# Finer-grained waits on split weights in the layer-0 QKV projection and the layer-1 compress stage, with a start flag added to the three-pass matmul helper

A Trainium2 kernel in raw Bass, reviewed for correctness before it was run.

## The reference

~~~python
import numpy as np
import jax
import jax.numpy as jnp
def _softmax(x, axis=-1):
    return jax.nn.softmax(x, axis=axis)
def _gelu(x):
    return jax.nn.gelu(x, approximate=True)
def _silu(x):
    return jax.nn.silu(x)
def _sigmoid(x):
    return jax.nn.sigmoid(x)
def _layernorm(x, axis=-1, eps=1e-05):
    m = jnp.mean(x, axis=axis, keepdims=True)
    v = jnp.var(x, axis=axis, keepdims=True)
    return (x - m) / jnp.sqrt(v + eps)
def _scatter_add(tgt, idx, src, axis=0):
    return tgt.at[idx].add(src)
def _segment_sum(src, seg, n):
    return jax.ops.segment_sum(src, seg, n)
kernel_name = 'mk_sandwich_d2_jaxref_r8_458bab'
def setup_inputs(seed: int=0):
    np.random.seed(seed)
    _w = jnp.asarray
    def _L0_attn_setup():
        import jax, jax.numpy as jnp
        import numpy as np
        HEADS = 32
        key = jax.random.key(seed)
        ks = jax.random.split(key, 5)
        H = 512
        B, S = (2, 256)
        w_scale = 1.0 / np.sqrt(H)
        return {'x': jax.random.normal(ks[0], (B, S, H), dtype=jnp.float32), 'attn_qkvw': jax.random.normal(ks[1], (H, 3 * H), dtype=jnp.float32) * w_scale, 'attn_qkvb': jax.random.normal(ks[2], (3 * H,), dtype=jnp.float32) * 0.02, 'attn_ow': jax.random.normal(ks[3], (H, H), dtype=jnp.float32) * w_scale, 'attn_ob': jax.random.normal(ks[4], (H,), dtype=jnp.float32) * 0.02}
    _L0_attn_in = _L0_attn_setup()
    def _L0_ffn_setup():
        import jax, jax.numpy as jnp
        import numpy as np
        _TRIPLES = [(1, 2, 3), (1, 4, 5), (1, 7, 6), (2, 4, 6), (2, 5, 7), (3, 4, 7), (3, 6, 5)]
        def _oct_struct():
            S = np.zeros((8, 8, 8), np.float32)
            S[0, 0, 0] = 1.0
            for i in range(1, 8):
                S[0, i, i] = 1.0
                S[i, 0, i] = 1.0
                S[i, i, 0] = -1.0
            for a, b, c in _TRIPLES:
                for x, y, z in ((a, b, c), (b, c, a), (c, a, b)):
                    S[x, y, z] = 1.0
                    S[y, x, z] = -1.0
            return jnp.asarray(S)
        S_OCT = _oct_struct()
        N_EMBD = 512
        HIDDEN = 1366
        def ternary_dequant(W):
            scale = jnp.mean(jnp.abs(W))
            Wq = scale * jnp.clip(jnp.round(W / scale), -1.0, 1.0)
            return W + jax.lax.stop_gradient(Wq - W)
        def oct_ternary_linear(xp, W):
            Wq = ternary_dequant(W)
            M = jnp.einsum('jik,jod->koid', S_OCT, Wq)
            return jnp.einsum('...id,koid->...ko', xp, M)
        key = jax.random.key(seed)
        k1, k2, k3, k4 = jax.random.split(key, 4)
        B, T = (2, 256)
        d8, h8 = (N_EMBD // 8, HIDDEN // 8)
        std_in = 1.0 / np.sqrt(N_EMBD)
        std_h = 1.0 / np.sqrt(HIDDEN)
        return {'x': jax.random.normal(k1, (B, T, N_EMBD), jnp.float32), 'w_gate': jax.random.normal(k2, (8, h8, d8), jnp.float32) * std_in, 'w_up': jax.random.normal(k3, (8, h8, d8), jnp.float32) * std_in, 'w_down': jax.random.normal(k4, (8, d8, h8), jnp.float32) * std_h}
    _L0_ffn_in = _L0_ffn_setup()
    def _L1_attn_setup():
        import jax, jax.numpy as jnp
        import numpy as np
        B, S, HID = (1, 256, 512)
        H, HK, D = (32, 8, 128)
        L = D // 4
        key = jax.random.key(seed)
        ks = jax.random.split(key, 7)
        s = 0.02
        return {'hidden_states': jax.random.normal(ks[0], (B, S, HID), jnp.float32), 'Wq': jax.random.normal(ks[1], (H * D, HID), jnp.float32) * s, 'Wk_down': jax.random.normal(ks[2], (HK * L, HID), jnp.float32) * s, 'Wv_down': jax.random.normal(ks[3], (HK * L, HID), jnp.float32) * s, 'Wk_up': jax.random.normal(ks[4], (HK * D, HK * L), jnp.float32) * s, 'Wv_up': jax.random.normal(ks[5], (HK * D, HK * L), jnp.float32) * s, 'Wo': jax.random.normal(ks[6], (HID, H * D), jnp.float32) * s}
    _L1_attn_in = _L1_attn_setup()
    def _L1_ffn_setup():
        import jax, jax.numpy as jnp
        import numpy as np
        B, S, D, O, R, E = (4, 256, 512, 512, 16, 8)
        SCALING = 32.0 / 16.0
        key = jax.random.key(seed)
        ks = jax.random.split(key, 7)
        x = jax.random.normal(ks[0], (B, S, D), dtype=jnp.float32)
        W_base = jax.random.normal(ks[1], (O, D), dtype=jnp.float32) * 0.02
        b_base = jnp.zeros((O,), dtype=jnp.float32)
        A_w = jax.random.normal(ks[2], (R, D), dtype=jnp.float32) * 0.02
        B_w = jax.random.normal(ks[3], (O, R), dtype=jnp.float32) * 0.02
        router_w = jax.random.normal(ks[4], (E, D), dtype=jnp.float32) * 0.02
        cores = jax.random.normal(ks[5], (E, R, R), dtype=jnp.float32)
        return {'x': x, 'W_base': W_base, 'b_base': b_base, 'A_w': A_w, 'B_w': B_w, 'router_w': router_w, 'cores': cores}
    _L1_ffn_in = _L1_ffn_setup()
    _d = {'L0_attn_x': _L0_attn_in['x'], 'L0_attn_attn_qkvw': _L0_attn_in['attn_qkvw'], 'L0_attn_attn_qkvb': _L0_attn_in['attn_qkvb'], 'L0_attn_attn_ow': _L0_attn_in['attn_ow'], 'L0_attn_attn_ob': _L0_attn_in['attn_ob'], 'L0_ffn_w_gate': _L0_ffn_in['w_gate'], 'L0_ffn_w_up': _L0_ffn_in['w_up'], 'L0_ffn_w_down': _L0_ffn_in['w_down'], 'L1_attn_Wq': _L1_attn_in['Wq'], 'L1_attn_Wk_down': _L1_attn_in['Wk_down'], 'L1_attn_Wv_down': _L1_attn_in['Wv_down'], 'L1_attn_Wk_up': _L1_attn_in['Wk_up'], 'L1_attn_Wv_up': _L1_attn_in['Wv_up'], 'L1_attn_Wo': _L1_attn_in['Wo'], 'L1_ffn_W_base': _L1_ffn_in['W_base'], 'L1_ffn_b_base': _L1_ffn_in['b_base'], 'L1_ffn_A_w': _L1_ffn_in['A_w'], 'L1_ffn_B_w': _L1_ffn_in['B_w'], 'L1_ffn_router_w': _L1_ffn_in['router_w'], 'L1_ffn_cores': _L1_ffn_in['cores']}
    _x0 = _d['L0_attn_x']
    _d['L0_attn_x'] = jax.random.normal(jax.random.fold_in(jax.random.key(seed), 1), (2, 512, 512), dtype=_x0.dtype)
    del _x0
    return _d
def reference(L0_attn_x, L0_attn_attn_qkvw, L0_attn_attn_qkvb, L0_attn_attn_ow, L0_attn_attn_ob, L0_ffn_w_gate, L0_ffn_w_up, L0_ffn_w_down, L1_attn_Wq, L1_attn_Wk_down, L1_attn_Wv_down, L1_attn_Wk_up, L1_attn_Wv_up, L1_attn_Wo, L1_ffn_W_base, L1_ffn_b_base, L1_ffn_A_w, L1_ffn_B_w, L1_ffn_router_w, L1_ffn_cores):
    def _L0_attn_ref(x, attn_qkvw, attn_qkvb, attn_ow, attn_ob):
        import jax, jax.numpy as jnp
        import numpy as np
        HEADS = 32
        B, S, H = x.shape
        hd = H // HEADS
        scale = 1.0 / np.sqrt(hd)
        qkv = x @ attn_qkvw + attn_qkvb
        qkv = qkv.reshape(B, S, 3, HEADS, hd)
        q = jnp.transpose(qkv[:, :, 0], (0, 2, 1, 3))
        k = jnp.transpose(qkv[:, :, 1], (0, 2, 1, 3))
        v = jnp.transpose(qkv[:, :, 2], (0, 2, 1, 3))
        scores = jnp.einsum('bhqd,bhkd->bhqk', q, k) * scale
        probs = jax.nn.softmax(scores, axis=-1)
        ctx = jnp.einsum('bhqk,bhkd->bhqd', probs, v)
        ctx = jnp.transpose(ctx, (0, 2, 1, 3)).reshape(B, S, H)
        return ctx @ attn_ow + attn_ob
    def _L0_ffn_ref(x, w_gate, w_up, w_down):
        import jax, jax.numpy as jnp
        import numpy as np
        _TRIPLES = [(1, 2, 3), (1, 4, 5), (1, 7, 6), (2, 4, 6), (2, 5, 7), (3, 4, 7), (3, 6, 5)]
        def _oct_struct():
            S = np.zeros((8, 8, 8), np.float32)
            S[0, 0, 0] = 1.0
            for i in range(1, 8):
                S[0, i, i] = 1.0
                S[i, 0, i] = 1.0
                S[i, i, 0] = -1.0
            for a, b, c in _TRIPLES:
                for x, y, z in ((a, b, c), (b, c, a), (c, a, b)):
                    S[x, y, z] = 1.0
                    S[y, x, z] = -1.0
            return jnp.asarray(S)
        S_OCT = _oct_struct()
        N_EMBD = 512
        HIDDEN = 1366
        def ternary_dequant(W):
            scale = jnp.mean(jnp.abs(W))
            Wq = scale * jnp.clip(jnp.round(W / scale), -1.0, 1.0)
            return W + jax.lax.stop_gradient(Wq - W)
        def oct_ternary_linear(xp, W):
            Wq = ternary_dequant(W)
            M = jnp.einsum('jik,jod->koid', S_OCT, Wq)
            return jnp.einsum('...id,koid->...ko', xp, M)
        B, T, D = x.shape
        xp = x.reshape(B, T, 8, D // 8)
        gate = oct_ternary_linear(xp, w_gate).reshape(B, T, -1)
        up = oct_ternary_linear(xp, w_up).reshape(B, T, -1)
        h = jax.nn.silu(gate) * up
        hp = h.reshape(B, T, 8, h.shape[-1] // 8)
        out = oct_ternary_linear(hp, w_down).reshape(B, T, D)
        return out
    def _L1_attn_ref(hidden_states, Wq, Wk_down, Wv_down, Wk_up, Wv_up, Wo):
        import jax, jax.numpy as jnp
        import numpy as np
        B, S, HID = (1, 256, 512)
        H, HK, D = (32, 8, 128)
        L = D // 4
        b, s, _ = hidden_states.shape
        q = (hidden_states @ Wq.T).reshape(b, s, H, D).transpose(0, 2, 1, 3)
        kc = (hidden_states @ Wk_down.T).reshape(b, s, HK, L).transpose(0, 2, 1, 3)
        vc = (hidden_states @ Wv_down.T).reshape(b, s, HK, L).transpose(0, 2, 1, 3)
        lat = jnp.concatenate([kc, vc], axis=-1).reshape(b, s, HK * 2 * L)
        k_cmp, v_cmp = jnp.split(lat, 2, axis=-1)
        k = (k_cmp @ Wk_up.T).reshape(b, s, HK, D).transpose(0, 2, 1, 3)
        v = (v_cmp @ Wv_up.T).reshape(b, s, HK, D).transpose(0, 2, 1, 3)
        n_rep = H // HK
        k = jnp.repeat(k, n_rep, axis=1)
        v = jnp.repeat(v, n_rep, axis=1)
        scale = 1.0 / jnp.sqrt(jnp.asarray(D, hidden_states.dtype))
        scores = jnp.einsum('bhqd,bhkd->bhqk', q, k) * scale
        causal = jnp.tril(jnp.ones((s, s), dtype=bool))
        scores = jnp.where(causal, scores, jnp.asarray(-1000000000.0, scores.dtype))
        attn = jax.nn.softmax(scores, axis=-1)
        out = jnp.einsum('bhqk,bhkd->bhqd', attn, v)
        out = out.transpose(0, 2, 1, 3).reshape(b, s, H * D)
        return out @ Wo.T
    def _L1_ffn_ref(x, W_base, b_base, A_w, B_w, router_w, cores):
        import jax, jax.numpy as jnp
        import numpy as np
        B, S, D, O, R, E = (4, 256, 512, 512, 16, 8)
        SCALING = 32.0 / 16.0
        result = jnp.einsum('bsd,od->bso', x, W_base) + b_base
        ax = jnp.einsum('bsd,rd->bsr', x, A_w)
        probs = jax.nn.softmax(jnp.einsum('bsd,ed->bse', x, router_w), axis=-1)
        per_expert = jnp.einsum('bsr,erq->bseq', ax, cores)
        mixed = jnp.einsum('bseq,bse->bsq', per_expert, probs)
        result = result + jnp.einsum('bsr,or->bso', mixed, B_w) * SCALING
        return result
    x = L0_attn_x
    x = x + _layernorm(_L0_attn_ref(_layernorm(x, axis=-1), L0_attn_attn_qkvw, L0_attn_attn_qkvb, L0_attn_attn_ow, L0_attn_attn_ob), axis=-1)
    x = x + _layernorm(_L0_ffn_ref(_layernorm(x, axis=-1), L0_ffn_w_gate, L0_ffn_w_up, L0_ffn_w_down), axis=-1)
    x = x + _layernorm(_L1_attn_ref(_layernorm(x, axis=-1), L1_attn_Wq, L1_attn_Wk_down, L1_attn_Wv_down, L1_attn_Wk_up, L1_attn_Wv_up, L1_attn_Wo), axis=-1)
    x = x + _layernorm(_L1_ffn_ref(_layernorm(x, axis=-1), L1_ffn_W_base, L1_ffn_b_base, L1_ffn_A_w, L1_ffn_B_w, L1_ffn_router_w, L1_ffn_cores), axis=-1)
    return x
_drawn_inputs = setup_inputs
def setup_inputs(seed=0):
    import zlib
    import numpy as np
    out = dict(_drawn_inputs(seed))
    spreads = {'L1_ffn_b_base': (0.0, 0.1)}
    factors = {'L1_attn_Wq': 3.485, 'L1_attn_Wk_up': 3.429}
    for name, (base, spread) in spreads.items():
        noise = np.random.default_rng([zlib.crc32(name.encode()), seed]).standard_normal(out[name].shape)
        drawn = base * np.exp(spread * noise) if base else spread * noise
        out[name] = jnp.asarray(drawn.astype(out[name].dtype))
    for name, factor in factors.items():
        out[name] = (out[name] * factor).astype(out[name].dtype)
    return out
~~~

## The kernel before

This version passed the check below.

Parts that the change does not touch are left out, as marked.

~~~python
from contextlib import ExitStack
import concourse.bass as bass
from concourse import mybir
F32 = mybir.dt.float32
F32R = mybir.dt.float32r
ACT = mybir.ActivationFunctionType
ALU = mybir.AluOpType
AX_X = mybir.AxisListType.X
P = 128
B, S, D = 2, 512, 512
TOK = B * S
NT = TOK // P
QT = S // P
KC = D // P
EPS = 1e-5
H0, HD0 = 32, 16
HPC = P // HD0
O8 = 8
DI = D // O8
DH = 1366 // O8
MAIN = P
REM = DH - MAIN
NHC = O8 + O8 // 2
GATE_AT, UP_AT, DOWN_AT, REM_AT, ABOVE_AT = (n * DH * O8 if n < 3 else 2 * DH * O8 + (n - 2) * D for n in range(5))
TERN = ABOVE_AT + DH * O8
H1, HK, D1 = 32, 8, 128
LAT = D1 // 4
REP = H1 // HK
NLAT = HK * LAT
LC = NLAT // P
R, E = 16, 8
LORA_SCALE = 32.0 / 16.0
TRIPLES = [(1, 2, 3), (1, 4, 5), (1, 7, 6), (2, 4, 6), (2, 5, 7), (3, 4, 7), (3, 6, 5)]
MASKED = -1.0e30
# ... lines 35 to 48 left out
OCT = octonion_table()
def settle(eng):
    eng.nop(nofuse=True)
def program(nc, a, out, stop="all"):
    with ExitStack() as whole:
        bank = [whole.enter_context(nc.psum_tensor(f"bank{i}", [P, 512], F32)) for i in range(8)]
        def sems(stack, names):
            got = [nc.alloc_semaphore(n) for n in names.split()]
# ... lines 57 to 61 left out
        def sb(stack, name, shape, dt=F32):
            return stack.enter_context(nc.sbuf_tensor(name, shape, dt))
# ... lines 64 to 67 left out
        x_mid = nc.dram_tensor("x_mid", (TOK, D), F32, kind="Internal").ap()
# ... lines 69 to 99 left out
def dump(nc, st, sems, out, what):
    (s,) = sems(st, "dumped")
    with nc.Block() as block:
        @block.sync
        def _(sp):
            dst = out.rearrange("(t p) h -> p t h", p=P)
            src = what if len(what.shape) == 3 else what.rearrange("p (t h) -> p t h", t=NT)
            sp.dma_start(dst, src).then_inc(s, 16)
            sp.wait_ge(s, 16)
def project_qkv(nc, st, sb, sems, bank, a, ident, neghalf, spare, ctx0, xT_hi, xT_lo, qk, v0):
# ... lines 110 to 130 left out
    NM = 2 * KC
    with nc.Block() as block:
        @block.sync
        def _(sp):
            for b, loaded in enumerate((x_in, x2_in)):
                sp.dma_start(x_res[:, b * QT:(b + 1) * QT, :], x_v[:, b * QT:(b + 1) * QT, :]).then_inc(loaded, 16)
            for n in range(3):
                sp.dma_start(raw[n], w_v[:, :, n * D:(n + 1) * D]).then_inc(w_sems[n], 16)
            sp.dma_start(bias[:, :], a["qkvb_cols"]).then_inc(small_in, 16)
            sp.dma_start(v_bias[:, :], a["qkvb"][2 * D:3 * D].rearrange("(a n) -> a n", a=1).to_broadcast([P, D])
                         ).then_inc(small_in, 16)
        @block.gpsimd
        def _(pool):
# ... lines 144 to 149 left out
            for b in range(B):
                of = slice(b * QT, (b + 1) * QT)
                pool.wait_ge(eps_added, b + 1)
                pool.tensor_tensor(rstd[:, of], veps[:, of], half[:, :], ALU.pow).then_inc(rstd_ok, 1)
            for n in (1, 2):
                pool.wait_ge(w_hi_ok, n + 1)
                pool.tensor_tensor(w_lo[:, :, n * D:(n + 1) * D], raw[n], w_hi[:, :, n * D:(n + 1) * D].bitcast(F32),
                                   ALU.subtract).then_inc(wk_lo_ok, 1)
        @block.scalar
        def _(act):
            nc.scalar.preload_act_table(ACT.Exp)
            def high_weights(n):
                act.wait_ge(w_sems[n], 16)
                act.activation(w_hi[:, :, n * D:(n + 1) * D], raw[n], ACT.Copy,
                               scale=scale if n == 0 else 1.0).then_inc(w_hi_ok, 1)
            def high(t):
                act.wait_ge(turned, t + 1)
                act.activation(xT_hi[:, :, t * P:(t + 1) * P], bank[t % 2][:, :].rearrange("p (c q) -> p c q", c=KC),
                               ACT.Copy).then_inc(xT_hi_ok, 1)
            def out(b, m):
                j = b * NM + m
                act.wait_ge(proj, j + 1)
                dst = qk[:, 1 if m < KC else 2, m % KC, b * S:(b + 1) * S]
                act.activation(dst, bank[2 + j % 4][:, :], ACT.Identity,
                               bias=bias_q[:, m:m + 1] if m < KC else bias[:, m:m + 1]).then_inc(out_hi, 1)
            for t in range(QT):
                if t:
                    high_weights(t - 1)
                high(t)
            act.wait_ge(small_in, 32)
            act.activation(bias_q[:, :], bias[:, 0:KC], ACT.Copy, scale=scale).then_inc(qbias_ok, 1)
            act.wait_ge(qbias_ok, 1)
            for b in range(B):
                for m in range(NM):
                    out(b, m)
                    if b == 0 and m < QT:
                        high(QT + m)
        @block.vector
        def _(dve):
            for b, loaded in enumerate((x_in, x2_in)):
                of = slice(b * QT, (b + 1) * QT)
                dve.wait_ge(loaded, 16)
                for t in range(b * QT, (b + 1) * QT):
                    dve.bn_stats(stats[:, t, :], x_res[:, t, :]).then_inc(stat, 1)
                dve.wait_ge(stat, (b + 1) * QT)
                for t in range(b * QT, (b + 1) * QT):
                    dve.bn_aggr(mv[:, t, :], stats[:, t, :]).then_inc(aggr, 1)
                dve.wait_ge(aggr, (b + 1) * QT)
                dve.tensor_scalar(veps[:, of], mv[:, of, 1], EPS, None, ALU.add).then_inc(eps_added, 1)
            def normalise(t):
                dve.wait_ge(rstd_ok, t // QT + 1)
                if t >= 2:
                    dve.wait_ge(turned, t - 1)
                dve.tensor_scalar(xn[:, t % 2, :], x_res[:, t, :], mv[:, t, 0:1], rstd[:, t:t + 1], ALU.subtract,
                                  ALU.mult).then_inc(normed, 1)
            def low(t):
                dve.wait_ge(xT_hi_ok, t + 1)
                dve.tensor_tensor(xT_lo[:, :, t * P:(t + 1) * P], bank[t % 2][:, :].rearrange("p (c q) -> p c q", c=KC),
                                  xT_hi[:, :, t * P:(t + 1) * P].bitcast(F32), ALU.subtract).then_inc(xT_lo_ok, 1)
            def out(b, m):
                j = b * NM + m
                dve.wait_ge(out_hi, j + 1)
                hi, lo = (1, 0) if m < KC else (2, 3)
                cols = slice(b * S, (b + 1) * S)
                dve.scalar_tensor_tensor(out=qk[:, lo, m % KC, cols], in0=bank[2 + j % 4][:, :],
                                         scalar=bias_q[:, m:m + 1] if m < KC else bias[:, m:m + 1],
                                         in1=qk[:, hi, m % KC, cols].bitcast(F32), op0=ALU.add,
                                         op1=ALU.subtract).then_inc(out_lo, 1)
            normalise(0)
            for t in range(QT):
                normalise(t + 1)
                low(t)
            dve.wait_ge(w_hi_ok, 1)
            dve.scalar_tensor_tensor(out=w_lo[:, :, 0:D], in0=raw[0], scalar=scale, in1=w_hi[:, :, 0:D].bitcast(F32),
                                     op0=ALU.mult, op1=ALU.subtract).then_inc(w_lo_ok, 1)
            normalise(QT + 1)
            dve.wait_ge(qbias_ok, 1)
            for b in range(B):
                for m in range(NM):
                    out(b, m)
                    if b == 0 and m < QT:
                        low(QT + m)
                        if m + 2 < QT:
                            normalise(QT + m + 2)
            dve.wait_ge(normed, NT)
            for t in range(NT):
                dve.wait_ge(proj, B * NM + t + 1)
                dve.tensor_tensor(v0[:, t, :], bank[6 + t % 2][:, :], v_bias[:, :], ALU.add).then_inc(v_out, 1)
        @block.tensor
        def _(pe):
            pe.wait_ge(ident_ok, 1)
            def turn(t):
                pe.wait_ge(normed, t + 1)
                if t >= 2:
                    pe.wait_ge(xT_lo_ok, t - 1)
                for c in range(KC):
                    mm = pe.transpose(bank[t % 2][:, c * P:(c + 1) * P], xn[:, t % 2, c * P:(c + 1) * P], ident[:, :])
                mm.then_inc(turned, 1)
            for t in range(QT):
                turn(t)
            pe.wait_ge(w_lo_ok, 1)
            for b in range(B):
                pe.wait_ge(xT_lo_ok, (b + 1) * QT)
                for m in range(NM):
                    j = b * NM + m
                    if b == 0 and m == KC:
                        pe.wait_ge(wk_lo_ok, 1)
                    if j >= 4:
                        pe.wait_ge(out_lo, j - 3)
                    three(pe, bank[2 + j % 4][:, :], [
                        (w_hi[:, c, m * P:(m + 1) * P], w_lo[:, c, m * P:(m + 1) * P],
                         xT_hi[:, c, b * S:(b + 1) * S], xT_lo[:, c, b * S:(b + 1) * S]) for c in range(KC)]
                    ).then_inc(proj, 1)
                    if b == 0 and m < QT:
                        turn(QT + m)
            pe.wait_ge(wk_lo_ok, 2)
            for t in range(NT):
                if t >= 2:
                    pe.wait_ge(v_out, t - 1)
                three(pe, bank[6 + t % 2][:, :], [
                    (xT_hi[:, c, t * P:(t + 1) * P], xT_lo[:, c, t * P:(t + 1) * P],
                     w_hi[:, c, 2 * D:3 * D], w_lo[:, c, 2 * D:3 * D]) for c in range(KC)]).then_inc(proj, 1)
def three(pe, dst, chunks, stop=True):
    steps = [p for s_hi, s_lo, m_hi, m_lo in chunks for p in ((s_hi, m_hi), (s_hi, m_lo), (s_lo, m_hi))]
    for n, (s, m) in enumerate(steps):
        mm = pe.matmul(dst, s, m, start=(n == 0), stop=(stop and n == len(steps) - 1))
    return mm
def attention0(nc, st, sb, sems, bank, a, ident, qk, v0, ctx0, xT_hi, xT_lo, tern, scales):
    parts = ternary_parts(tern)
    N_W = O8 * DH * DI
    SCALE_OF = (0, 1, 2, 2)
    ones_sq = sb(st, "ones_sq", [P, P])
    sums = sb(st, "sums", [P, 4])
    means = sb(st, "means", [P, 4])
    half = sb(st, "half", [P, 2, 3])
    t_cleared, w_in, summed, totalled, means_ok, down_ok, half_ok, scales_ok, above_ok, minus_ok = sems(
        st, "T_cleared T_w_in T_summed T_totalled T_means T_down_mean T_half T_scales T_above T_minus")
    G = 4
    NB = QT
    TURNS = 4
    U = TURNS * NB * G
    LOOPS = B * H0 // (G * TURNS)
    BEHIND = 7
    FULL = 96
    ROWS = FULL + 2
    VW = 32
    both = [sb(st, f"stack{u}", [P, G, 2, S], F32R)[:, :, :, :] for u in range(TURNS // 2)]
    both += [buf[:, :, :].rearrange("p c (n s) -> p c n s", n=2) for buf in (xT_hi, xT_lo)]
    stack = [[buf[0:ROWS, h, :, :] for h in range(G)] for buf in both]
    zero_one = sb(st, "zero_one", [P, 2])
    vst = [sb(st, f"values{i}", [P, QT, G, VW]) for i in range(2)]
    pT = [sb(st, f"pT{i}", [P, G, S]) for i in range(2)]
    cT = sb(st, "ctxT", [P, S])
    mrow = sb(st, "max_rows", [2 * G, S], F32R)
    negmax = [sb(st, f"negmax{i}", [P, QT, G]) for i in range(2)]
    msplit = sb(st, "max_split", [P, QT, G, 2], F32R)
    rden = sb(st, "rden", [P, QT, G])
    (cleared, zeros_ok, ones_ok, scored, maxed, mhi_ok, msplit_ok, m_turned, mrow_ok, max_in, v_ok,
     rescored, exped, weighted, cT_ok, c_turned, inverted, normed) = sems(
        st, "B_cleared B_zeros B_ones B_scored B_maxed B_mhi B_msplit B_m_turned B_mrow "
            "B_max_in B_v B_rescored B_exped B_weighted B_cT B_c_turned B_inverted B_normed")
    stk = [sems(st, " ".join(f"B_stack{u}_{h}" for h in range(G))) for u in range(TURNS)]
    def positive(n):
        return not isinstance(n, int) or n > 0
    def iterations(eng, blocks):
        for q in range(TURNS * NB):
            blocks(0, q, False)
        with eng.Fori(1, LOOPS) as i:
            for q in range(TURNS * NB):
                blocks(i, q, False)
        for q in range(BEHIND + 1):
# ... lines 321 to 325 left out
    def columns(i, u):
        at = i * (TURNS // B * G * HD0) + u // B * G * HD0
        return slice(at, at + G * HD0) if isinstance(i, int) else bass.ds(at, G * HD0)
    with nc.Block() as block:
        @block.sync
# ... lines 331 to 400 left out
        def _(pe):
# ... lines 402 to 421 left out
            def context(i, q):
# ... lines 423 to 428 left out
                for h in range(G):
                    mm = pe.matmul(bank[6][h * VW:(h + 1) * VW, :], vst[u % 2][:, t, h, :], pT[q % 2][:, h, :],
                                   start=(t == 0), stop=(t == NB - 1))
                mm.then_inc(weighted, 1)
            def turn_maxima(i, u):
                t = i * TURNS + u
# ... lines 435 to 439 left out
                for q in range(QT):
                    mm = pe.transpose(bank[7][0:2 * G, q * P:(q + 1) * P],
                                      msplit[:, q, :, :].bitcast(F32).rearrange("p h n -> p (h n)"), ident[:, :])
                mm.then_inc(m_turned, 1)
            def turn_context(i, u, ends):
                t = i * TURNS + u
# ... lines 446 to 452 left out
                for q in range(QT):
                    mm = pe.transpose(bank[7][:, q * P:(q + 1) * P], cT[:, q * P:(q + 1) * P], ident[:, :])
                mm.then_inc(c_turned, 1)
            def blocks(i, q, follow):
                again, weigh = earlier(i, q, BEHIND), earlier(i, q, BEHIND + 1)
# ... lines 458 to 485 left out
        def _(dve):
# ... lines 487 to 501 left out
            def split_maxima(i, u):
# ... lines 503 to 508 left out
                dve.tensor_tensor(msplit[:, :, :, 1], negmax[u % 2][:, :, :], msplit[:, :, :, 0].bitcast(F32),
                                  ALU.subtract).then_inc(msplit_ok, 1)
            def normalise(i, u):
                t, b = i * TURNS + u, u % B
# ... lines 513 to 520 left out
                dve.tensor_tensor(dst, heads[:, :, :, 0:HD0],
                                  rden[:, :, :, None].to_broadcast([P, QT, G, HD0]), ALU.mult).then_inc(normed, 1)
            def magnitudes():
                dve.wait_ge(t_cleared, 3)
# ... lines 525 to 528 left out
            def set_scales():
                dve.wait_ge(totalled, 1)
                dve.tensor_scalar(means[:, 0:2], bank[0][:, 0:2], 0.5 / N_W, None, ALU.mult).then_inc(means_ok, 1)
                dve.tensor_scalar(means[:, 2:4], bank[0][:, 2:4], 1.0 / N_W, None, ALU.mult).then_inc(means_ok, 1)
                dve.wait_ge(means_ok, 2)
                dve.tensor_tensor(means[:, 2:3], means[:, 2:3], means[:, 3:4], ALU.add).then_inc(down_ok, 1)
                dve.wait_ge(down_ok, 1)
                dve.tensor_scalar(half[:, 0, :], means[:, 0:3], 0.5, None, ALU.mult).then_inc(half_ok, 1)
                dve.tensor_scalar(half[:, 1, :], means[:, 0:3], -0.5, None, ALU.mult).then_inc(half_ok, 1)
                dve.tensor_copy(scales[:, 0:2], means[:, 0:2]).then_inc(scales_ok, 1)
                dve.tensor_tensor(scales[:, 2:3], means[:, 1:2], means[:, 2:3], ALU.mult).then_inc(scales_ok, 1)
                dve.wait_ge(half_ok, 2)
            def ternary(n):
# ... lines 542 to 548 left out
                dve.scalar_tensor_tensor(out=part, in0=part, scalar=half[:, 1, s:s + 1], in1=above, op0=ALU.is_lt,
                                         op1=ALU.subtract).then_inc(minus_ok, 1)
            def blocks(i, q, follow):
                if follow and q == 0:
# ... lines 553 to 609 left out
def middle(nc, st, sb, sems, bank, a, ident, neghalf, x_res, ctx0, xT_hi, xT_lo, x_mid, tern,
# ... lines 611 to 619 left out
    HALVES = (slice(0, DI), slice(DI, P))
# ... lines 621 to 630 left out
    DOWN_BY_POOL, REM_BY_ACT = 30, 28
# ... lines 632 to 662 left out
    HI = O8 // 2
    def tile_of(buf, t):
        return buf[:, t, :] if isinstance(t, int) else buf[:, bass.ds(t, 1), :]
    def columns_of(buf, t):
        return buf[:, :, t * P:(t + 1) * P] if isinstance(t, int) else buf[:, :, bass.ds(t * P, P)]
    def steps(eng, before, step):
        before()
        step(0, True, False)
# ... lines 671 to 675 left out
    with nc.Block() as block:
# ... lines 677 to 731 left out
        def _(pe):
            def turn(src, dst, sem):
                for c in range(KC):
                    mm = pe.transpose(dst[:, c * P:(c + 1) * P], src[:, c * P:(c + 1) * P], ident[:, :])
                mm.then_inc(sem, 1)
            def turn_ctx(t, first):
                pe.wait_ge(cs_ok, t + 1)
# ... lines 739 to 758 left out
            def gate_up(t, g, first):
# ... lines 760 to 762 left out
                for m, b in ((m_gate, bank[2 + g]), (m_up, bank[5 + g])):
# ... lines 764 to 766 left out
                    for n, (s, c) in enumerate((s, c) for c in range(KC) for s in (tT_hi, tT_lo)):
                        mm = pe.matmul(dst, s[:, c, :], mats[c], start=(n == 0), stop=(n == 2 * KC - 1))
                mm.then_inc(gu_done, 1)
            def turn_hidden(t, g):
                pe.wait_ge(h_ok, 3 * t + g + 1)
                for c in range(KC):
                    n = g * KC + c
                    mm = pe.transpose(bank[2 + g][:, c * P:(c + 1) * P], h[:, n * P:(n + 1) * P], ident[:, :])
                mm.then_inc(h_turned, 1)
            def down(t, g):
                pe.wait_ge(hT_lo_ok, 3 * t + g + 1)
# ... lines 778 to 781 left out
                if g == 2:
                    mm.then_inc(d_done, 1)
            def step(t, first, last):
                pe.wait_ge(tT_lo_ok, t + 1)
# ... lines 786 to 813 left out
        def _(act):
# ... lines 815 to 825 left out
            def split_x2(t):
                act.wait_ge(x2_turned, t + 1)
                settle(act)
                act.activation(columns_of(xT_hi, t), quads(bank[0]), ACT.Copy).then_inc(xT_hi_ok, 1)
            def copies(n, m):
                for dst, src, sign in by_act[n:m]:
                    last = act.activation(dst, src, ACT.Copy, scale=sign)
                return last
            def before():
# ... lines 835 to 837 left out
                split_ctx(0, True)
                copies(16, len(into["up"])).then_inc(up_ok, 1)
                split_x1(0, True)
                copies(64, len(by_act)).then_inc(act_copied, 1)
            def gate(t, g, first):
                n = D if g < 2 else O8 * REM
# ... lines 844 to 853 left out
            def step(t, first, last):
# ... lines 855 to 867 left out
                if not first:
                    act.wait_ge(applied[2], t)
                act.activation(y2[:, :], bank[1][:, :], ACT.Copy, scale=scales[:, 2:3]).then_inc(y2_ok, 1)
            steps(act, before, step)
            split_x2(NT - 1)
        @block.vector
        def _(dve):
            def statistics(n, t, src, ready, first):
# ... lines 876 to 888 left out
                dve.tensor_scalar(veps[:, n, :], mv[:, n, 1:2], EPS, None, ALU.add).then_inc(eps_ok[n], 1)
            def apply(n, t, dst, src):
                dve.wait_ge(rstd_ok[n], t + 1)
                dve.tensor_scalar(dst, src, mv[:, n, 0:1], rstd[:, n, :], ALU.subtract, ALU.mult
# ... lines 893 to 904 left out
            def first_norm(t, first):
                if not first:
                    dve.wait_ge(x_turned, t)
                apply(1, t, xn1[:, :], tile_of(x_res, t))
            def low(sem_hi, t, dst, hi, src, sem):
                dve.wait_ge(sem_hi, t + 1)
                dve.tensor_tensor(dst, src, hi.bitcast(F32), ALU.subtract).then_inc(sem, 1)
            def second_residual(t, first):
                statistics(2, t, y2[:, :], y2_ok, first)
# ... lines 914 to 925 left out
            def before():
# ... lines 927 to 930 left out
                low(cT_hi_ok, 0, cT_lo[:, :, :], cT_hi[:, :, :], quads(bank[0]), cT_lo_ok)
                copies(34, len(into["gate"])).then_inc(gate_ok, 1)
                dve.wait_ge(x_in, 32)
                attention_out(0, True)
# ... lines 935 to 939 left out
                low(tT_hi_ok, 0, tT_lo[:, :, :], tT_hi[:, :, :], quads(bank[0]), tT_lo_ok)
                copies(100, len(by_dve)).then_inc(dve_copied, 1)
                dve.wait_ge(zeroed, 1)
            def hidden(t, g, first):
# ... lines 944 to 990 left out
def attention1(nc, st, sb, sems, bank, a, ident, xT_hi, xT_lo, y1):
    SUB = NLAT // (2 * LAT)
# ... lines 993 to 996 left out
    HQ = REP
    W = HQ * D1
    STEPS = B * HQ
# ... lines 1000 to 1011 left out
    PIECES = 3
# ... lines 1013 to 1038 left out
    def high(act, kind, g, h, start=False):
# ... lines 1040 to 1050 left out
        else:
# ... lines 1052 to 1054 left out
            sem = wo_hi_ok
        act.activation(hi, raw, ACT.Copy).then_inc(sem, 1)
    def low(pool, kind, g, h):
        raw, hi, lo = views(kind, h)
        done, sem = {"wu": (wu_hi_ok, wu_lo_ok), "wq": (wq_hi_ok, wq_lo_ok), "wo": (wo_hi_ok, wo_lo_ok)}[kind]
        pool.wait_ge(done, (g * HQ + h if kind == "wq" else g) + 1)
        pool.tensor_tensor(lo, raw, hi.bitcast(F32), ALU.subtract).then_inc(sem, 1)
    with ExitStack() as tmp:
        compress(nc, tmp, sb, sems, bank, a, ident, identr, mask, xT_hi, xT_lo, y1, lat_hi, lat_lo, SUB, HQ, load,
# ... lines 1064 to 1082 left out
    SCALE = D1 ** -0.5
    SCORES = ((0, ((3, 0),)), (1, ((2, 0), (0, 3 * P))), (2, ((1, 0),)))
    ORDER = [(b, q, at) for b, tiles in SCORES for q, at in tiles]
    BANK_MAXED = {3: 1, 2: 3, 0: 3, 1: 4}
    PROB_AT = [0, P, 3 * P, 6 * P]
    TURNS = ((3, ((0, 0),)), (4, ((1, 0), (3, 3 * P))), (5, ((2, 0),)))
    T_AT = {0: 0, 1: 4 * P, 3: 7 * P, 2: 8 * P}
    T_BANK = ((3, 0, 4 * P), (4, 4 * P, 4 * P), (5, 8 * P, 2 * P))
    def out_bank(s, drained):
        return bank[0] if drained and s >= STEPS and (s - STEPS) % 2 == 0 else bank[6]
    def kv_piece(s):
# ... lines 1094 to 1097 left out
        return None
    def steps(eng, step):
        for s in range(STEPS):
            step(0, s, True, False)
# ... lines 1102 to 1108 left out
    with nc.Block() as block:
# ... lines 1110 to 1127 left out
        def _(pe):
            def scores(g, s, first):
# ... lines 1130 to 1133 left out
                for bk, tiles in SCORES:
                    if not (first and s == 0):
                        pe.wait_ge(exped, QT * (n - 1) + {0: 1, 1: 3, 2: 4}[bk])
                    for q, at in tiles:
# ... lines 1138 to 1144 left out
                        mm = pe.matmul(dst, qT_lo[:, cols], kT_hi[:, b, keys], start=False, stop=True)
                    mm.then_inc(scored, 1)
            def queries(g, s, first):
                busy = not (first and s <= 6)
# ... lines 1149 to 1159 left out
            def weigh(g, s, last):
# ... lines 1161 to 1166 left out
                for n, (t, (v, p)) in enumerate(passes):
                    mm = pe.matmul(bank[7][:, t * P:S], v[:, b, t * D1:(t + 1) * D1],
                                   p[:, T_AT[t]:T_AT[t] + (QT - t) * P], start=(n == 0),
                                   stop=(n == len(passes) - 1), skip_group_check=True)
                mm.then_inc(weighted, 1)
            def outputs(g, s, drained=False):
                m = g * STEPS + s - 5
# ... lines 1174 to 1186 left out
            def keys_values(g, b, piece, before_step):
# ... lines 1188 to 1194 left out
                else:
                    for i in range(2):
                        t = 2 * (piece - 1) + i
                        mm = three(pe, bank[7][:, i * D1:(i + 1) * D1], [
                            (lat_hi[:, b, LC + c, t * P:(t + 1) * P], lat_lo[:, b, LC + c, t * P:(t + 1) * P],
                             wu_hi[:, 1, c, :], wu_lo[:, 1, c, :]) for c in range(LC)])
                mm.then_inc(kv_done, 1)
            def turn(g, s, first):
                n = g * STEPS + s
# ... lines 1204 to 1206 left out
                for bk, tiles in TURNS:
                    for t, at in tiles:
                        for q in range(t, QT):
                            col = at + (q - t) * P
                            mm = pe.transpose(bank[bk][:, col:col + P],
                                              probs[:, PROB_AT[q] + t * P:PROB_AT[q] + (t + 1) * P], ident[:, :])
                    mm.then_inc(turned, 1)
            def step(g, s, first, last):
                scores(g, s, first)
# ... lines 1216 to 1235 left out
        def _(act):
# ... lines 1237 to 1244 left out
            def q_high(n):
                act.wait_ge(projected, n + 1)
                act.activation(qT_hi[:, :], bank[6][:, :], ACT.Copy, scale=SCALE).then_inc(q_hi_ok, 1)
            def c_high(g, s):
                n = g * STEPS + s
# ... lines 1250 to 1284 left out
        def _(dve):
            def kv_low(count, b, piece):
# ... lines 1287 to 1290 left out
                else:
                    cols = slice((piece - 1) * 2 * D1, piece * 2 * D1)
                    dve.tensor_tensor(v_lo[:, b, cols], bank[7][:, 0:2 * D1], v_hi[:, b, cols].bitcast(F32),
                                      ALU.subtract).then_inc(kv_lo_ok, 1)
            def q_low(n):
                dve.wait_ge(q_hi_ok, n + 1)
# ... lines 1297 to 1311 left out
            def step(g, s, first, last):
# ... lines 1313 to 1324 left out
                for q in (0, 1, 2, 3):
                    tile = probs[:, PROB_AT[q]:PROB_AT[q] + (q + 1) * P]
                    dve.tensor_scalar(tile, tile, rden[:, q:q + 1], None, ALU.mult).then_inc(normed, 1)
                if not (first and s == 0):
                    c_low(g, s)
# ... lines 1330 to 1334 left out
                for x, (bk, at, width) in enumerate(T_BANK):
                    dve.wait_ge(pT_hi_ok, 3 * n + x + 1)
                    dve.tensor_tensor(pT_lo[:, at:at + width], bank[bk][:, 0:width],
                                      pT_hi[:, at:at + width].bitcast(F32), ALU.subtract).then_inc(pT_lo_ok, 1)
            for piece in range(PIECES):
                kv_low(piece + 1, 0, piece)
# ... lines 1341 to 1345 left out
def compress(nc, st, sb, sems, bank, a, ident, identr, mask, xT_hi, xT_lo, y1, lat_hi, lat_lo, SUB, HQ, load, high,
             low):
    PAIR = 2 * LAT
# ... lines 1349 to 1355 left out
    with nc.Block() as block:
# ... lines 1357 to 1363 left out
        def _(pool):
# ... lines 1365 to 1370 left out
            for h in range(HQ):
                low(pool, "wq", 0, h)
        def kept(buf, b, hk, rows):
            cols = slice(hk * (S // 8), (hk + 1) * (S // 8))
            return buf[rows, bass.ds(b, 1), :, cols].rearrange("p one c t -> p (one c) t")
        def tokens(bk, i, rows):
            return bk[rows, :].rearrange("p (t c two) -> p two c t", two=2, c=2 * LC)[:, i, :, :]
        @block.scalar
        def _(act):
            nc.scalar.preload_act_table(ACT.Exp)
            for c in range(KC):
                act.wait_ge(w_in[c], 16)
                for i in range(2):
                    act.activation(hi[:, c, :, i, :], raw[:, c, :, :], ACT.Copy).then_inc(hi_ok, 1)
            act.activation(identr[:, :], ident[:, :], ACT.Copy).then_inc(const_ok, 1)
            act.wait_ge(masked, 1)
            act.activation(mask[:, :], maskf[:, :], ACT.Copy).then_inc(const_ok, 1)
            high(act, "wu", 0, 0, True)
            for h in range(HQ):
                high(act, "wq", 0, h, True)
            def job(b, hk):
                act.wait_ge(done, b * HK + hk + 1)
                for i in range(2):
                    rows = slice(i * PAIR, (i + 1) * PAIR)
                    settle(act)
                    act.activation(kept(lat_hi, b, hk, rows), tokens(bank[hk], i, rows), ACT.Copy).then_inc(out_hi, 1)
            with act.Fori(0, B) as b:
                for hk in range(HK):
                    job(b, hk)
        @block.vector
        def _(dve):
            for c in range(KC):
                for i in range(2):
                    dve.wait_ge(hi_ok, 2 * c + i + 1)
                    dve.tensor_tensor(lo[:, c, :, i, :], raw[:, c, :, :], hi[:, c, :, i, :].bitcast(F32), ALU.subtract
                                      ).then_inc(lo_ok, 1)
            with dve.Fori(0, B) as b:
                for hk in range(HK):
                    dve.wait_ge(out_hi, 2 * (b * HK + hk) + 2)
                    for i in range(2):
                        rows = slice(i * PAIR, (i + 1) * PAIR)
                        dve.tensor_tensor(kept(lat_lo, b, hk, rows), tokens(bank[hk], i, rows),
                                          kept(lat_hi, b, hk, rows).bitcast(F32), ALU.subtract).then_inc(out_lo, 1)
        @block.tensor
        def _(pe):
            pe.wait_ge(lo_ok, 2 * KC)
            def job(b, hk):
                if not (isinstance(b, int) and b == 0):
                    pe.wait_ge(out_lo, 2 * (b * HK + hk - HK) + 2)
                three(pe, bank[hk][:, :], [
                    (hi[:, c, hk, :, :].rearrange("p a n -> p (a n)"), lo[:, c, hk, :, :].rearrange("p a n -> p (a n)"),
                     xT_hi[:, c, b * S:(b + 1) * S], xT_lo[:, c, b * S:(b + 1) * S]) for c in range(KC)]
                ).then_inc(done, 1)
            for b in range(B):
                for hk in range(HK):
                    job(b, hk)
def cores_ffn(nc, st, sb, sems, bank, a, ident, neghalf, y1, x_mid, out):
    NS = R + E
    wb_raw = sb(st, "wb_raw", [P, KC, D])
    wb_hi = sb(st, "wb_hi", [P, KC, D], F32R)
    wb_lo = sb(st, "wb_lo", [P, KC, D], F32R)
    ar_raw = sb(st, "ar_raw", [P, KC, NS])
    ar_hi = sb(st, "ar_hi", [P, KC, NS], F32R)
    ar_lo = sb(st, "ar_lo", [P, KC, NS], F32R)
    cores = sb(st, "cores_T", [R, P])
    b_w = sb(st, "b_w", [R, D])
    cb = sb(st, "cores_b", [P, D])
    bb = sb(st, "b_base", [P, D])
    x = sb(st, "x_last", [P, NT, D])
    xn = sb(st, "xn_last", [P, D])
    tT_hi = [sb(st, f"eT_hi{i}", [P, KC, P], F32R) for i in range(2)]
    tT_lo = [sb(st, f"eT_lo{i}", [P, KC, P], F32R) for i in range(2)]
    y = sb(st, "y_last", [P, D])
    negmax = sb(st, "negmaxE", [P, 1])
    ex = sb(st, "expE", [P, E])
    den = sb(st, "denE", [P, 1])
    rden = sb(st, "rdenE", [P, 1])
    route = sb(st, "route", [P, E])
    z = sb(st, "z", [P, E, R])
    zT = sb(st, "zT", [P, P])
    stats0 = sb(st, "stats_y1", [P, NT, 6])
    mv0 = sb(st, "mv_y1", [P, NT, 2])
    veps0 = sb(st, "veps_y1", [P, NT])
    rstd0 = sb(st, "rstd_y1", [P, NT])
    half0 = sb(st, "neghalf_y1", [P, NT])
    nmr0 = sb(st, "shift_y1", [P, NT])
    stats = sb(st, "statsE", [P, 2, 6])
    mv = sb(st, "mvE", [P, 2, 2])
    veps = sb(st, "vepsE", [P, 2, 1])
    rstd = sb(st, "rstdE", [P, 2, 1])
    (x_in, ar_in, x_rest_in, nmr_ok, w_in, small_in, wb_hi_ok, wb_lo_ok, ar_hi_ok, ar_lo_ok, cb_done, cb_ok, stat0, aggr0, eps0, half_ok,
     rstd0_ok, applied0, x3_ok, turned, tT_hi_ok, tT_lo_ok, small_done, maxed, exped, inverted, routed, z_ok, z_turned,
     zT_ok, out_done, y_ok, x4_ok, stored) = sems(
        st, "E_x_in E_ar_in E_x_rest_in E_nmr E_w_in E_small_in E_wb_hi E_wb_lo E_ar_hi E_ar_lo E_cb_done E_cb E_stat0 E_aggr0 E_eps0 E_half "
            "E_rstd0 E_applied0 E_x3 E_turned E_tT_hi E_tT_lo E_small_done E_maxed E_exped E_inverted E_routed E_z "
            "E_z_turned E_zT E_out_done E_y E_x4 E_stored")
    stat, aggr, eps_ok, rstd_ok, applied = (sems(st, " ".join(f"E_{n}{k}" for k in (1, 2)))
                                            for n in ("stat", "aggr", "eps", "rstd", "applied"))
# ... lines 1469 to 1471 left out
    def quads(b):
        return b[:, :].rearrange("p (c q) -> p c q", c=KC)
    def steps(eng, step):
        for odd in range(2):
            step(odd, odd, True)
# ... lines 1477 to 1481 left out
    GROUPS = (slice(0, 2), slice(2, NT))
    def tile(t, n):
        return isinstance(t, int) and t == n
    with nc.Block() as block:
# ... lines 1486 to 1501 left out
        def _(pool):
# ... lines 1503 to 1508 left out
            for n, of in enumerate(GROUPS):
                pool.wait_ge(eps0, n + 1)
                pool.tensor_tensor(rstd0[:, of], veps0[:, of], half0[:, of], ALU.pow).then_inc(rstd0_ok, 1)
                if n == 0:
                    power(0, 0)
# ... lines 1514 to 1529 left out
        def _(pe):
            def turn_x(t, first=False):
# ... lines 1532 to 1534 left out
                for c in range(KC):
                    mm = pe.transpose(bank[1][:, c * P:(c + 1) * P], xn[:, c * P:(c + 1) * P], ident[:, :])
                mm.then_inc(turned, 1)
            turn_x(0, True)
            pe.wait_ge(small_in, 48)
# ... lines 1540 to 1566 left out
        def _(act):
# ... lines 1568 to 1584 left out
            act.wait_ge(cb_done, 1)
            act.activation(cb[:, :], bank[4][:, :], ACT.Copy, scale=LORA_SCALE).then_inc(cb_ok, 1)
            normalise(1)
            def step(t, odd, ahead):
# ... lines 1589 to 1601 left out
        def _(dve):
# ... lines 1603 to 1640 left out
            def group_statistics(n):
                of = GROUPS[n]
                for t in range(NT)[of]:
                    dve.bn_stats(stats0[:, t, :], y1[:, t, :]).then_inc(stat0, 1)
                dve.wait_ge(stat0, of.stop)
                for t in range(NT)[of]:
                    dve.bn_aggr(mv0[:, t, :], stats0[:, t, :]).then_inc(aggr0, 1)
                dve.wait_ge(aggr0, of.stop)
                dve.tensor_scalar(veps0[:, of], mv0[:, of, 1], EPS, None, ALU.add).then_inc(eps0, 1)
            def shift(n):
                of = GROUPS[n]
                dve.wait_ge(rstd0_ok, n + 1)
                dve.scalar_tensor_tensor(out=nmr0[:, of], in0=mv0[:, of, 0], scalar=-1.0, in1=rstd0[:, of],
                                         op0=ALU.mult, op1=ALU.mult).then_inc(nmr_ok, 1)
            group_statistics(0)
            shift(0)
# ... lines 1657 to 1672 left out
            def step(t, odd, ahead):
# ... lines 1674 to 1684 left out
                if not tile(t, 0):
                    dve.wait_ge(z_turned, t)
                dve.tensor_scalar(route[:, :], ex[:, :], rden[:, :], None, ALU.mult).then_inc(routed, 1)
                dve.wait_ge(routed, t + 1)
                dve.tensor_tensor(z[:, :, :], route[:, :, None].to_broadcast([P, E, R]),
                                  bank[2][:, None, 0:R].to_broadcast([P, E, R]), ALU.mult).then_inc(z_ok, 1)
                if not tile(t, NT - 1):
                    low(t + 1, 1 - odd)
# ... lines 1693 to 1704 left out
def kernel(**inputs):
# ... lines 1706 to 1734 left out
    for name, v in laid.items():
        v = _np.ascontiguousarray(v)
        arrays[f"in_{name}"] = v
        aps[name] = nc.dram_tensor(f"in_{name}", v.shape, _mybir.dt.from_np(v.dtype), kind="ExternalInput").ap()
    out = nc.dram_tensor("out_0", (TOK, D), F32, kind="ExternalOutput").ap()
# ... lines 1740 to 1743 left out
~~~

## The change

The change lets TensorE begin two projections before all of their low-order weight halves exist. In `project_qkv` the Q part of `w_lo` is produced in four 128-column pieces, and each projection block waits only for its own piece. In `compress` the first job waits chunk by chunk on `lo_ok`. `three` gains a `start` argument so that one accumulation group can be built from several calls.

~~~diff
--- before.py
+++ after.py
@@ -219,10 +219,13 @@
             for t in range(QT):
                 normalise(t + 1)
                 low(t)
             dve.wait_ge(w_hi_ok, 1)
-            dve.scalar_tensor_tensor(out=w_lo[:, :, 0:D], in0=raw[0], scalar=scale, in1=w_hi[:, :, 0:D].bitcast(F32),
-                                     op0=ALU.mult, op1=ALU.subtract).then_inc(w_lo_ok, 1)
+            for m in range(KC):
+                of = slice(m * P, (m + 1) * P)
+                dve.scalar_tensor_tensor(out=w_lo[:, :, of], in0=raw[0][:, :, of], scalar=scale,
+                                         in1=w_hi[:, :, of].bitcast(F32), op0=ALU.mult, op1=ALU.subtract
+                                         ).then_inc(w_lo_ok, 1)
             normalise(QT + 1)
             dve.wait_ge(qbias_ok, 1)
             for b in range(B):
                 for m in range(NM):
@@ -246,13 +249,14 @@
                     mm = pe.transpose(bank[t % 2][:, c * P:(c + 1) * P], xn[:, t % 2, c * P:(c + 1) * P], ident[:, :])
                 mm.then_inc(turned, 1)
             for t in range(QT):
                 turn(t)
-            pe.wait_ge(w_lo_ok, 1)
             for b in range(B):
                 pe.wait_ge(xT_lo_ok, (b + 1) * QT)
                 for m in range(NM):
                     j = b * NM + m
+                    if b == 0 and m < KC:
+                        pe.wait_ge(w_lo_ok, m + 1)
                     if b == 0 and m == KC:
                         pe.wait_ge(wk_lo_ok, 1)
                     if j >= 4:
                         pe.wait_ge(out_lo, j - 3)
@@ -268,12 +272,12 @@
                     pe.wait_ge(v_out, t - 1)
                 three(pe, bank[6 + t % 2][:, :], [
                     (xT_hi[:, c, t * P:(t + 1) * P], xT_lo[:, c, t * P:(t + 1) * P],
                      w_hi[:, c, 2 * D:3 * D], w_lo[:, c, 2 * D:3 * D]) for c in range(KC)]).then_inc(proj, 1)
-def three(pe, dst, chunks, stop=True):
+def three(pe, dst, chunks, start=True, stop=True):
     steps = [p for s_hi, s_lo, m_hi, m_lo in chunks for p in ((s_hi, m_hi), (s_hi, m_lo), (s_lo, m_hi))]
     for n, (s, m) in enumerate(steps):
-        mm = pe.matmul(dst, s, m, start=(n == 0), stop=(stop and n == len(steps) - 1))
+        mm = pe.matmul(dst, s, m, start=(start and n == 0), stop=(stop and n == len(steps) - 1))
     return mm
 def attention0(nc, st, sb, sems, bank, a, ident, qk, v0, ctx0, xT_hi, xT_lo, tern, scales):
     parts = ternary_parts(tern)
     N_W = O8 * DH * DI
@@ -1412,16 +1416,20 @@
                         dve.tensor_tensor(kept(lat_lo, b, hk, rows), tokens(bank[hk], i, rows),
                                           kept(lat_hi, b, hk, rows).bitcast(F32), ALU.subtract).then_inc(out_lo, 1)
         @block.tensor
         def _(pe):
-            pe.wait_ge(lo_ok, 2 * KC)
             def job(b, hk):
                 if not (isinstance(b, int) and b == 0):
                     pe.wait_ge(out_lo, 2 * (b * HK + hk - HK) + 2)
-                three(pe, bank[hk][:, :], [
-                    (hi[:, c, hk, :, :].rearrange("p a n -> p (a n)"), lo[:, c, hk, :, :].rearrange("p a n -> p (a n)"),
-                     xT_hi[:, c, b * S:(b + 1) * S], xT_lo[:, c, b * S:(b + 1) * S]) for c in range(KC)]
-                ).then_inc(done, 1)
+                for c in range(KC):
+                    if b == 0 and hk == 0:
+                        pe.wait_ge(lo_ok, 2 * (c + 1))
+                    mm = three(pe, bank[hk][:, :], [
+                        (hi[:, c, hk, :, :].rearrange("p a n -> p (a n)"),
+                         lo[:, c, hk, :, :].rearrange("p a n -> p (a n)"),
+                         xT_hi[:, c, b * S:(b + 1) * S], xT_lo[:, c, b * S:(b + 1) * S])],
+                        start=(c == 0), stop=(c == KC - 1))
+                mm.then_inc(done, 1)
             for b in range(B):
                 for hk in range(HK):
                     job(b, hk)
 def cores_ffn(nc, st, sb, sems, bank, a, ident, neghalf, y1, x_mid, out):
~~~

## The check

The check is the build for the chip, then a run in the instruction-level simulator with its race detector on. The run must end, and the outputs must be finite and agree with the reference within bounds. The ways it can end:

A. it passes
B. a data race: two accesses to the same memory (SBUF, PSUM or DRAM) that nothing orders, a PSUM bank conflict among them
C. a semaphore race: a wait that different increments can meet, or an increment or clear that is not ordered with a wait and can change what the wait sees
D. deadlock or hang: instructions wait on each other for ever, whether the build finds the cycle, the simulator stops, or the run times out
E. NaN or inf turns up in an output or on the way
F. wrong values: finite, but they differ from the reference by more than the check allows
G. a read of memory that was never written or still holds another tile's data, or an access out of bounds
H. the build refuses the kernel: no space, an operand or instruction that the hardware rules do not allow, or a check of the builder such as low-precision accumulation
I. the chip stops the program with an error

## The review, before the run

**`w_lo`, columns 0 to 512 (highest risk).** VectorE writes it in four pieces `w_lo[:, :, of]`, each followed by `.then_inc(w_lo_ok, 1)`. With KC = 4 and P = 128 the pieces cover exactly 0:512.

TensorE block m reads `w_lo[:, c, m * P:(m + 1) * P]` for every c. Piece m holds all four c rows of those columns, and `pe.wait_ge(w_lo_ok, m + 1)` requires pieces 0..m. The waits are 1, 2, 3, 4 and the increments total 4, all from one in-order engine. At b = 1 no wait is needed because 4 was already reached.

The matching `w_hi` columns come from ScalarE. VectorE waits `w_hi_ok` ≥ 1 before the first piece, so `w_lo_ok` carries that order to TensorE.

**Overlap that is now allowed.** TensorE may read piece 0 while VectorE writes piece 1. The bytes are disjoint, although the strided spans interleave. The earlier version already let GpSimd write `w_lo[:, :, D:2D]` while TensorE read the Q columns, since `wk_lo_ok` is waited only at m == KC. It passed, so interleaved disjoint patterns are not reported as races for fp32 SBUF operands of two engines such as these.

**Deadlock in `project_qkv`.** VectorE issues the four pieces with no wait between them. `normalise(5)` then needs `turned` ≥ 4, which the first four `turn` calls supply before any `w_lo_ok` wait. `turn(4)` needs `normed` ≥ 5 and `xT_lo_ok` ≥ 3, both issued before the pieces. `turn(5)` needs `normed` ≥ 6, which follows the pieces and does not depend on block 1. No cycle.

**PSUM in `project_qkv`.** Banks 2 to 5 are first used at j = 0..3 and reused under `out_lo, j - 3`, unchanged. Banks 0 and 1 are still guarded by `xT_lo_ok, t - 1`.

**`compress` semaphores.** VectorE increments `lo_ok` twice per c, in c order, after waiting `hi_ok` ≥ 2c + i + 1. The wait `2 * (c + 1)` therefore means that both i halves of chunks 0..c exist, in `hi` as well as `lo`. The values are 2, 4, 6, 8 and the last equals the old `2 * KC`. Every later job follows job (0, 0) on the same engine. `b` is a Python int here, so `b == 0 and hk == 0` is decided at build time.

**`compress` accumulation.** Each job still issues 12 matmuls into `bank[hk]`. `start` is true only for c = 0, n = 0; `stop` only for c = 3, n = 2. No other start falls inside the group, so the PSUM written-bits are cleared once, as the Trainium skill's PSUM page requires of an accumulation group. A semaphore wait between two matmuls does not change the bits. `done` is attached to the last `mm`, so ScalarE and VectorE still read a finished bank. Reuse at b = 1 still waits `out_lo`.

**Shapes, build, numerics.** `raw[0]` already matches a `[P, KC, D]` operand, and slicing an AP again is done elsewhere (`both` into `stack`). `bitcast(F32)` on a strided `w_hi` slice was used before. All operands start at partition 0. The arithmetic and the matmul order within each group are unchanged.

**Least trusted place.** `three(pe, dst, chunks, start=True, stop=True)` puts the new parameter ahead of `stop`. A hidden caller passing `False` as a fourth positional argument would now suppress `start`, and its sums would be wrong. Every visible call either passes nothing there or uses keywords, but several call sites are not shown.

Chances: A 0.91, B 0.02, C 0.01, D 0.01, E 0.005, F 0.03, G 0.005, H 0.01, I 0.00.

Forecast: A.

## The result

The version passed the check.

## Which parts matter

Each of these was run through the same check:

- the change without its part at lines 223 to 224 (from `dve.scalar_tensor_tensor(out=w_lo[:, :, 0:D], in0=raw[0], scalar=scale`) of the kernel before: deadlocked ("DeadlockException: Deadlock detected! / simulate(): machine quiescent with 43 timeline(s) still parked — deadlock: /   core 0 I-101: parked on SemWait { wait: SyncWait { sync_type: semaphore, id: 118, ant_name: Some("A_proj"), wait_mode: sem_ge_imm, wait_value: Some(2), wait_reg: None }, receive_overhead_ns: 8 }")
- the change without its part at lines 1420 to 1423 (from `three(pe, bank[hk][:, :], [`) of the kernel before: read memory that it had not written, or went out of bounds ("RuntimeError: Attempt to read data for sbuf tensor wkv_hi (id: 77) accessed memory that's potentially conflicting with /   - m_down (line 63, ")

## Why

**Q part of `w_lo`.** VectorE writes four pieces, m = 0 to 3. Each piece covers all KC contraction rows of 128 columns and ends in `.then_inc(w_lo_ok, 1)`. TensorE's block m reads `w_lo[:, c, m * P:(m + 1) * P]` for every c, behind `pe.wait_ge(w_lo_ok, m + 1)`. Waits of 1, 2, 3, 4 meet a total of 4 increments, all made by one engine in piece order. `dve.wait_ge(w_hi_ok, 1)` stands before the pieces, so the same semaphore also covers ScalarE's Q columns of `w_hi`. Blocks at b = 1 come later on TensorE and need no new wait.

**That count decides, and a run shows it.** With the single old instruction put back and the new waits kept, the simulated run deadlocked. In code order, VectorE makes its only increment of `w_lo_ok`. TensorE's block 0 asks for 1 and passes. Block 1 asks for 2, and no instruction is left that would raise the semaphore.

ScalarE's `out(0, 1)` has j = 1 and waits `proj` ≥ 2, an increment that block 1 would make. So ScalarE waits for TensorE, and TensorE waits for an increment that never comes. The message names the outer wait, `A_proj` with value 2, which among the printed waits fits only j = 1. The TensorE wait itself is not in the printed text and is read from the code.

**The direction of the split.** Block m needs every c of its own columns, so splitting by column matches the reader. A split by c with the same waits would have let block 0 read rows not yet written (not run).

**`compress`, weights.** VectorE increments `lo_ok` twice per chunk in c order, each time after `hi_ok` ≥ 2c + i + 1. `pe.wait_ge(lo_ok, 2 * (c + 1))` therefore covers both i halves of chunk c, in `hi` and in `lo`. Job (0, 0) asks for 2, 4, 6, 8, and the last value equals the old `2 * KC`. All later jobs follow it on TensorE.

The second run put back the old single `three` call while the old wait at the head of the block stayed deleted. Nothing then ordered TensorE after the weight split. The simulator refused a read of `wkv_hi` as conflicting with `m_down`. From the names, this is the weights' high half lying where an earlier stage's tensor had been; both declarations are left out. The per-chunk wait is thus the only guard of these operands.

**`compress`, accumulation.** Four calls of `three` now form one group of 12 matmuls in `bank[hk]`. `start=(c == 0)` with `start and n == 0` leaves one start, and `stop=(c == KC - 1)` leaves one stop. If `three` had kept `start=(n == 0)`, each chunk's first matmul would have overwritten the sum so far, and only the last chunk would have survived: wrong values, unless a check on open accumulation groups refused it first (not run). By the Trainium skill's page "PSUM — Partial Sum Buffer", such a start clears the written-bits of the bank in the quadrants written. `done` sits on the last `mm`, so readers still see a complete bank.

**Not settled.** Neither the new `start` parameter nor the rewritten waits in `project_qkv` were tried alone. How much TensorE gains is not shown. Call sites of `three` in left-out lines are covered only by the pass of the whole version.

## On a chip

No chip run is shown. The Trainium skill's page "TensorE: Matmul & The Clock Gate" says that TensorE can pull weight loads ahead of matmuls in flight; how this behaves around the new waits between matmuls is settled by nothing shown. The semaphore counts themselves rest on the code and do not depend on timing.

## The review in hindsight

The review forecast A and was right. The deciding steps were the two counts: "The waits are 1, 2, 3, 4 and the increments total 4" for `w_lo_ok`, and "The values are 2, 4, 6, 8 and the last equals the old `2 * KC`" for `lo_ok`. The two runs with a part left out fail where these counts or waits are broken: one increment against a wait of 2, and no wait at all before the reads of `wkv_hi`.

The review also followed `w_hi` and `hi` through the same semaphores, and this was needed: the second run stopped on the high half, not the low one.

One step is looser than it sounds. "It passed, so interleaved disjoint patterns are not reported as races" infers the detector's behaviour from an earlier pass. That GpSimd's writes and TensorE's reads were unordered there is visible in the code, so the inference is fair for these SBUF operands, but the firm ground is that the byte ranges are disjoint.

The place it trusted least, the new parameter set ahead of `stop` in `three`, was a reasonable choice: a hidden positional argument would have changed meaning. The pass speaks against such a caller having changed the result.

## What to carry to other kernels

When one wait is split into several finer ones, count the producer's increments again together with the waits: one increment left against a wait of 2 stopped the whole kernel. When a blanket wait is deleted, name for each operand, high half and low half alike, the new wait that replaces it, because here the per-chunk wait was the only thing that held back a read of memory still counted as another tensor's. When one accumulation group is spread over several helper calls, check that the group's first matmul and no later one carries the start flag, since a start clears the written-bits and overwrites.
